# A change to a kernel

A Trainium2 kernel in raw Bass. Each change is traced through the code before it is run; then its result is given, and at the end why.

## The inputs

From the reference program:

~~~python
kernel_name = 'mk_adj_preln_d4_adj_512_a4b08d'
~~~

The reference program's inputs, by name, type and shape:

~~~text
x: float32 [2708, 512]
adj: float32 [2708, 2708]
L0_gnn_W: float32 [512, 512]
L0_gnn_a: float32 [1024, 1]
L0_gnn_wtrans: float32 [1024, 512]
L1_gnn_W: float32 [512, 512]
L1_gnn_a1: float32 [64, 8]
L1_gnn_a2: float32 [64, 8]
L1_gnn_a_ln: float32 [64]
L1_gnn_b_ln: float32 [64]
L2_gnn_W: float32 [512, 512]
L3_gnn_weight: float32 [512, 512]
L3_gnn_bias: float32 [512]
L3_gnn_node_w: float32 [512, 1]
L3_gnn_edge_w: float32 [512, 512]
~~~

## The kernel

This version passes the check below. Parts that the changes do not touch are left out, as marked.

~~~python
from contextlib import ExitStack
import concourse.bass as bass
from concourse import mybir
F32 = mybir.dt.float32
F16 = mybir.dt.float16
BF16 = mybir.dt.bfloat16
ALU = mybir.AluOpType
ACT = mybir.ActivationFunctionType
AXX = mybir.AxisListType.X
RMAX = bass.bass_isa.ReduceOp.max
RADD = bass.bass_isa.ReduceOp.add
P = 128
N = 2708
T = -(-N // P)
NP = T * P
LAST = N - (T - 1) * P
D = 512
KC = D // P
H = 8
DH = D // H
# ... lines 21 to 37 left out
class Kit:
    def __init__(self, nc, stack, prefix):
        self.nc, self.stack, self.prefix, self.semaphores = nc, stack, prefix, []
    def sb(self, name, shape, dt=F32, side=None):
        return self.stack.enter_context(self.nc.sbuf_tensor(f"{self.prefix}_{name}", [P] + list(shape), dt, side=side))
    def ps(self, name, shape, dt=F32):
        return self.stack.enter_context(self.nc.psum_tensor(f"{self.prefix}_{name}", [P] + list(shape), dt))
    def sems(self, names):
        made = [self.nc.alloc_semaphore(f"{self.prefix}_{n}") for n in names.split()]
        self.semaphores += made
        return made
# ... lines 49 to 105 left out
        last = pe.matmul(out, a_lo[:, k, :], b_hi[:, k, columns], start=False, stop=(k == KC - 1), skip_group_check=True)
# ... lines 107 to 174 left out
        for _ in self.atanh_steps(*of):
            pass
    def tanh(self, *of):
        for _ in self.tanh_steps(*of):
            pass
def answers(act, asked, answered, questions):
    for n, (out, function, of, scale) in enumerate(questions):
        act.wait_ge(asked, n + 1)
        act.activation(out, of, function, scale=scale).then_inc(answered, 1)
def setup(nc, dram, keep):
    with ExitStack() as stack:
        kit = Kit(nc, stack, "setup")
# ... lines 187 to 189 left out
            def _(sp):
                sp.dma_start(keep["ident"][:], dram["ident"]).then_inc(loaded, 16)
                sp.wait_ge(loaded, 16)
            @block.vector
            def _(dve):
                dve.wait_ge(loaded, 16)
                dve.tensor_copy(keep["ident16"][:], keep["ident"][:]).then_inc(made, 1)
            @block.gpsimd
            def _(pool):
                pool.memset(keep["ones16"][:], 1.0).then_inc(made, 1)
                pool.wait_ge(made, 2)
        kit.close()
def prep0(nc, dram, keep):
    with ExitStack() as stack:
        kit = Kit(nc, stack, "p0")
        x_all, h = kit.sb("x_all", [T, D]), kit.sb("h", [2, D])
# ... lines 206 to 234 left out
        aln, bln = w[:, 1, 2, 0:DH], w[:, 1, 2, DH:2 * DH]
# ... lines 236 to 239 left out
        with nc.Block() as block:
# ... lines 241 to 280 left out
            def _(act):
                def normalise(t, b):
# ... lines 283 to 285 left out
                    act.activation(h[:, b, :], flat(x_all[:, ds(t, 1), :]), ACT.Relu,
                                   bias=nmr[:, b:b + 1], scale=rstd[:, b:b + 1]).then_inc(h_ready, 1)
# ... lines 288 to 354 left out
            def _(pool):
                pool.memset(ones32[:], 1.0)
                pool.memset(hsum[:], 0.0).then_inc(zero_made, 1)
                pool.wait_ge(zero_made, 1)
                def add(t, b):
                    wait_count(pool, h_ready, t + 1, gate)
                    wait_count(pool, hsum_made, t + 2, gate)
                    pool.tensor_tensor(hsum[:], hsum[:], h[:, b, :], ALU.add).then_inc(hsum_made, 1)
                add(0, 0)
                add(1, 1)
                with pool.Fori(2, T - 1, 2) as t:
                    for b in range(2):
                        add(t + b, b)
# ... lines 368 to 436 left out
def attention0(nc, dram, keep):
    with ExitStack() as stack:
        kit = Kit(nc, stack, "m0")
# ... lines 440 to 445 left out
        vx, top, sign, one = kit.sb("vx", [2, 2, 2]), kit.sb("top", [2, 2]), kit.sb("sign", [2, 2]), kit.sb("one", [1])
# ... lines 447 to 471 left out
        with nc.Block() as block:
# ... lines 473 to 540 left out
            def _(pool):
                pool.memset(sign[:, 0, :], 1.0)
                pool.memset(sign[:, 1, :], -1.0)
                pool.memset(one[:], 1.0).then_inc(set_up, 1)
                pool.wait_ge(set_up, 1)
                for n, (to, r0, r1, value) in enumerate(((ones_packed, 0, 32, 1.0), (ones_packed, 32, 64, 0.0), (ones_packed, 64, P, 1.0),
                                                         (shrink, 0, 32, 1.0), (shrink, 32, 64, 1 / LS))):
                    pool.memset(to[r0:r1, :], value).then_inc(ones_made, 1)
                    pool.wait_ge(ones_made, n + 1)
                pool.memset(at16[:, 1, HJ - 1], 0.0)
                pool.memset(at32[:, 1, HJ - 1], 0.0).then_inc(blank_made, 1)
            @block.scalar
            def _(act):
# ... lines 554 to 563 left out
                def exp(m):
                    j = m % T
                    act.wait_ge(sc_made, m + 1)
                    if m >= RE:
                        act.wait_ge(pm_made, m - RE + 1)
                    act.activation(e[:, m % RE, 0], sc[:, m % RS, 0], ACT.Exp, bias=keep["v02"][:, j:j + 1])
                    act.activation(e[:, m % RE, 1], sc[:, m % RS, 1], ACT.Exp, bias=negv[:, j:j + 1], scale=-1.0).then_inc(e_made, 1)
# ... lines 571 to 589 left out
                def minus(ib, q):
# ... lines 591 to 597 left out
                def elu(ib):
                    act.wait_ge(iso_made, 2 * ib + 2)
                    act.activation(o[:], y[:], ACT.Exp, bias=one[:, 0:1]).then_inc(elu_made, 1)
# ... lines 601 to 643 left out
            def _(dve):
# ... lines 645 to 695 left out
                def plus(ib):
                    dve.wait_ge(x_in, 16 * (ib + 1))
                    dve.wait_ge(iso_made, 2 * ib + 2)
                    dve.scalar_tensor_tensor(x[:], y[:], -1.0, x[:], ALU.max, ALU.add).then_inc(plus_made, 1)
# ... lines 700 to 791 left out
            def _(pe):
# ... lines 793 to 796 left out
                def products(ib, j, q):
                    m, n = ib * T + j, 2 * ib + q
                    if j == 0:
# ... lines 800 to 803 left out
                        if ib >= 2 and q == 0:
                            pe.wait_ge(rden_made, ib - 1)
# ... lines 806 to 841 left out
def prep1(nc, dram, keep):
    with ExitStack() as stack:
        kit = Kit(nc, stack, "p1")
        x_all, h = kit.sb("x_all", [T, D]), kit.sb("h", [2, D])
# ... lines 846 to 861 left out
        x_in = kit.sems(" ".join(f"x_in{c}" for c in range(len(CHUNKS))))
        s = dict(zip("stats mv var std rstd nmr".split(), kit.sems("stats mv var std rstd nmr")))
        c_stored = kit.sems("c_stored0 c_stored1")
        (w_in, gate, v_in, link, h_ready, tp_ready, hi_ready, lo_done, prod_done, c_made, sq_made, ss_done,
         dots_done, sd_need, sd_made, g_made, g_all, e_need, e_made, up_ready, upt_made, upt_copied,
         rows_out, w2_in, w2_hi_made, w2_lo_made, w2_out) = kit.sems(
            "w_in gate v_in link h_ready tp_ready hi_ready lo_done prod_done c_made sq_made ss_done "
            "dots_done sd_need sd_made g_made g_all e_need e_made up_ready upt_made upt_copied rows_out w2_in w2_hi_made w2_lo_made w2_out")
        x_t = tiles(dram["x1"])
        with nc.Block() as block:
            @block.sync
            def _(sp):
                for ring in (lo_done, prod_done, c_made, sq_made, ss_done, dots_done):
# ... lines 875 to 877 left out
                for c, (t0, n) in enumerate(CHUNKS):
                    sp.dma_start(x_all[:, t0:t0 + n, :], x_t[:, t0:t0 + n, :]).then_inc(x_in[c], 16)
# ... lines 880 to 883 left out
                sp.dma_start(w2[:], dram["w2"].rearrange("(k p) n -> p k n", p=P)).then_inc(w2_in, 16)
                def store(t, b):
                    sp.wait_ge(c_made, done(t))
# ... lines 887 to 900 left out
            def _(act):
                def normalise(t, b):
                    act.wait_ge(s["nmr"], t + 1)
                    act.wait_ge(tp_ready, free(t))
                    act.activation(h[:, b, :], flat(x_all[:, ds(t, 1), :]), ACT.Relu,
                                   bias=nmr[:, b:b + 1], scale=rstd[:, b:b + 1]).then_inc(h_ready, 1)
# ... lines 907 to 910 left out
                def finish(t, b):
                    act.wait_ge(prod_done, done(t))
                    act.wait_ge(c_stored[b], 8 * (t - b) + 16)
                    act.activation(c_out[:, b, :], main[:, b, :], ACT.Copy, scale=1 / WS).then_inc(c_made, 1)
                    act.wait_ge(ss_done, free(t))
                    act.activation(sq[:, b, :], main[:, b, :], ACT.Square, scale=1 / WS).then_inc(sq_made, 1)
                def weights_2(k):
                    act.wait_ge(w2_in, 16)
# ... lines 919 to 923 left out
                act.activation(ss[:], ss[:], ACT.Sqrt, scale=1 / (DH - 1)).then_inc(sd_made, 1)
                act.wait_ge(e_need, 1)
                for n, (to, of, by) in enumerate(((d1, nv, -1.0), (d2, nv, -0.2), (f1, t1, 0.8), (f2, t2, -0.8))):
                    act.activation(to[:], of[:], ACT.Exp, scale=by).then_inc(e_made, 1)
            @block.tensor
            def _(pe):
                def transpose(t, b):
                    pe.wait_ge(h_ready, t + 1)
                    pe.wait_ge(lo_done, free(t))
                    for k in range(KC):
                        last = pe.transpose(tp[:, b, k, :], h[:, b, k * P:(k + 1) * P], keep["ident"][:])
                    last.then_inc(tp_ready, 1)
                def products(t, b):
                    pe.wait_ge(lo_done, done(t))
                    pe.wait_ge(sq_made, free(t))
                    split_product(pe, main[:, b, :], hT_hi[:, b], hT_lo[:, b], w_hi, w_lo, slice(0, D))
                    pe.wait_ge(dots_done, done(t - 1))
                    last = split_product(pe, small[:, b, 0:2 * H], hT_hi[:, b], hT_lo[:, b], w_hi, w_lo, slice(D, NX))
                    last.then_inc(prod_done, 1)
                pipeline(pe, (2, transpose), (1, products),
                         before=[(-1, lambda: pe.wait_ge(w_in, 32))])
                pe.wait_ge(up_ready, 1)
                for n in range(2):
                    last = pe.transpose(tp[0:4 * T, n, 0, :], t1[:, 4 * n:4 * n + 4, :].rearrange("p h t -> p (h t)"), keep["ident"][:])
                last.then_inc(upt_made, 1)
            @block.gpsimd
            def _(pool):
                pool.wait_ge(g_made, 1)
                pool.partition_all_reduce(gall[:], gm[:], P, RMAX).then_inc(g_all, 1)
            @block.vector
            def _(dve):
# ... lines 955 to 959 left out
                heads = lambda ap: ap.rearrange("p (h e) -> p h e", e=DH)
# ... lines 961 to 974 left out
                pipeline(dve, (0, dots), (2, split), (5, lambda t, b: moments(dve, t, b, x_all, stats, mv, std, s, gate)),
                         (4, lambda t, b: shift(dve, t, b, mv, std, rstd, nmr, h_ready, s, gate)), (0, sum_squares),
                         before=[(t0 - 6, lambda c=c: here(c)) for c, (t0, n) in enumerate(CHUNKS)]
# ... lines 978 to 1001 left out
                dve.wait_ge(e_made, 4)
# ... lines 1003 to 1006 left out
STEEP = 2.0 ** 80
LS = 2048.0
YW = DH + 1
BLOCKS = [(2 * i, min(2, IB - 2 * i)) for i in range(-(-IB // 2))]
def attention1(nc, dram, keep):
    with ExitStack() as stack:
        kit = Kit(nc, stack, "m1")
        NB, NPAIR = len(BLOCKS), T // 2
        ALL = H * NB
        RB, RA, RU = 4, 3, 3
        OWN = [(4, 9) if n % 2 == 0 else (6,) for n in range(NB - 1)] + [(1, 4, 6, 9)]
        asked = [(n, p) for n in range(NB) for p in range(NPAIR) if p not in OWN[n]]
# ... lines 1019 to 1025 left out
        nvs, ff, ison = kit.sb("nvs", [H, T]), kit.sb("ff", [H, T, 2]), kit.sb("ison", [T])
        aln, bln = kit.sb("aln", [DH]), kit.sb("bln", [DH])
# ... lines 1028 to 1033 stand in the diff
        acc = kit.ps("acc", [2, 4, 512])
        COPY = slice(32, 32 + LAST)
        r, f1, f2, d1, d2, nv = (keep[n] for n in ("r1", "f1", "f2", "d1", "d2", "nv"))
        iso = keep["iso"]
# ... lines 1038 to 1046 stand in the diff
            i0, nb = BLOCKS[n]
            return 2 * nb, 2 * i0
# ... lines 1049 to 1056 left out
        def made_by(a):
            k, i = divmod(a, len(asked))
            n, p = asked[i]
            return (k * NB + n) * T + 2 * p + 2
        def pack_y(eng, k):
            eng.wait_ge(neg_made, 2 * k + 2)
            eng.dma_start(y12[COPY, k % 2, T - 1, 0], y12[0:LAST, k % 2, T - 1, 1]).then_inc(y_packed, 16)
            eng.dma_start(y2[COPY, k % 2, T - 1, 0], y2[0:LAST, k % 2, T - 1, 1]).then_inc(y_packed, 16)
        with nc.Block() as block:
            @block.sync
            def _(sp):
                def load_c(k):
                    src = dram["c1"].rearrange("(t p) (k e) -> k p t e", p=P, e=DH)[k]
                    for hf in range(2):
                        sp.dma_start(c[:, k % 2, part(hf), 0:DH], src[:, part(hf), :]).then_inc(c_in[2 * (k % 2) + hf], 16)
                def load_u(g):
                    k, n = divmod(g, NB)
                    i0, nb = BLOCKS[n]
                    src = dram["rows1"].rearrange("(k t) p -> k (t p)", k=H)[k:k + 1, i0 * BW:(i0 + nb) * BW]
                    sp.dma_start(u[:, g % RU, 0:nb, :].rearrange("p n c -> p (n c)"), src.broadcast_to([P, nb * BW])).then_inc(u_in[g % RU], 16)
# ... lines 1077 to 1083 stand in the diff
                sp.dma_start(aln[:], dram["aln"].broadcast_to([P, DH])).then_inc(ln_in, 16)
                sp.dma_start(bln[:], dram["bln"].broadcast_to([P, DH])).then_inc(ln_in, 16)
                load_u(0)
                for i, (i0, nb) in enumerate(BLOCKS):
                    sp.dma_start(at[:, i0:i0 + nb], dram["at16"].rearrange("i p t c -> p i t c")[:, i0:i0 + nb]).then_inc(at_in[i], 16)
                    if i < 2:
                        load_u(i + 1)
# ... lines 1091 to 1111 stand in the diff
                        pool.wait_ge(mean_made, 2 * k)
# ... lines 1113 to 1118 stand in the diff
                    if k >= 2:
                        act.wait_ge(b_used, (k - 1) * NB * T)
                    act.activation(hi, yf[:, part(hf), :], ACT.Copy, scale=1 / LS).then_inc(yhi_made, 1)
                def low(g):
                    nt, t0 = size(g % NB)
# ... lines 1124 to 1126 left out
                    act.activation(lowp[:, 0:nt], acc_view(g, nt)[:, :, 1], ACT.Copy, scale=1 / LS).then_inc(low_made, 1)
                def compare(g, p):
                    k, n = divmod(g, NB)
                    a, nb = k * len(asked) + asked.index((n, p)), BLOCKS[n][1]
                    if a >= RA:
                        act.wait_ge(b_ready, made_by(a - RA))
                    if (g, p) == (0, NPAIR - 1):
                        act.wait_ge(nv_packed, 32)
                    for i in range(2):
                        act.activation(pair(above, a % RA, nb)[:, i], u[:, g % RU, 0:nb], ACT.Relu,
                                       bias=nvs[:, k, 2 * p + i:2 * p + i + 1], scale=STEEP).then_inc(above_made, 1)
                act.wait_ge(set_up, 1)
                for of in (nv, nvs):
                    act.dma_start(of[COPY, :, T - 1], of[0:LAST, :, T - 1], allow_slow_non_contiguous=True).then_inc(nv_packed, 16)
                split(0, 0, 0)
                split(0, 1, 0)
                for g in range(ALL):
                    k, n = divmod(g, NB)
                    act.wait_ge(u_in[g % RU], 16 * (g // RU + 1))
# ... lines 1146 to 1151 stand in the diff
                            split(k + 1, *SPLIT_AT[n, p])
                        if g == 0 and p in (2, 3):
# ... lines 1154 to 1160 stand in the diff
                    k, n = divmod(g, NB)
                    i0, nb = BLOCKS[n]
# ... lines 1163 to 1166 left out
                    if (n, p) in asked:
                        a = k * len(asked) + asked.index((n, p))
# ... lines 1169 to 1171 left out
                    else:
                        dve.wait_ge(u_in[g % RU], 16 * (g // RU + 1))
                        if (g, p) == (0, NPAIR - 1):
                            dve.wait_ge(nv_packed, 32)
# ... lines 1176 to 1179 left out
                def settle(g, p):
                    k, n = divmod(g, NB)
                    nt, t0 = size(n)
                    if p == 4:
                        dve.wait_ge(low_made, g + 1)
                        dve.tensor_tensor(both[:, 0:nt], acc_view(g, nt)[:, :, 0], lowp[:, 0:nt], ALU.add).then_inc(both_made, 1)
                    if p == 5:
                        dve.wait_ge(both_made, g + 1)
                        dve.tensor_tensor(both[:, 0:nt], both[:, 0:nt],
                                          ff[:, k, t0:t0 + nt, :].unsqueeze(3).broadcast_to([P, nt, 2, YW]), ALU.mult).then_inc(part_made, 1)
                    if p == 6:
                        dve.wait_ge(part_made, g + 1)
                        dve.tensor_tensor(num[:, 0:nt], both[:, 0:nt, 0], both[:, 0:nt, 1], ALU.add).then_inc(num_made, 1)
                    if p == 7:
                        dve.wait_ge(num_made, g + 1)
                        dve.tensor_scalar(den[:, 0:nt], num[:, 0:nt, DH], 1e-30, None, ALU.max).then_inc(den_made, 1)
                    if p == 8:
                        dve.wait_ge(den_made, g + 1)
                        dve.reciprocal(den[:, 0:nt], den[:, 0:nt]).then_inc(rden_made, 1)
                    if p == 9:
                        dve.wait_ge(rden_made, g + 1)
                        if g >= 2:
                            dve.wait_ge(y_out[g % 2], 16 * (g // 2))
                        dve.tensor_tensor(yo[:, g % 2, 0:nt], num[:, 0:nt, 0:DH], den[:, 0:nt].unsqueeze(2).broadcast_to([P, nt, DH]),
                                          ALU.mult).then_inc(yo_made, 1)
                    if p == 10:
# ... lines 1206 to 1211 stand in the diff
                    dve.tensor_tensor(half, half, over_tiles(r[:, k, part(hf)], DH), ALU.mult).then_inc(scaled, 1)
                def stretch(k, hf):
                    dve.wait_ge(scaled, 2 * k + hf + 1)
                    half = c[:, k % 2, part(hf), 0:DH]
                    dve.tensor_tensor(half, half, aln[:].unsqueeze(1).broadcast_to([P, HT, DH]), ALU.mult).then_inc(chat_made, 1)
                def weigh(k, n, hf):
# ... lines 1218 to 1220 left out
                    elif k > 0:
                        dve.wait_ge(c_made, 2 * k)
# ... lines 1223 to 1234 left out
                def sum_half(k, hf):
                    dve.wait_ge(chat_made, 2 * k + hf + 1)
                    dve.tensor_reduce(csp[:, hf, :], c[:, k % 2, part(hf), 0:DH].rearrange("p t e -> p e t"), AXX, ALU.add).then_inc(half_made, 1)
                def sum_head(k):
                    dve.wait_ge(half_made, 2 * k + 2)
                    if k > 0:
                        dve.wait_ge(cs_made, k)
                    dve.tensor_tensor(csp[:, 2, :], csp[:, 0, :], csp[:, 1, :], ALU.add).then_inc(csp_made, 1)
                def mean(k, hf):
                    dve.wait_ge(cs_made, k + 1)
                    dve.wait_ge(ylo_made, turn(k, 1, 1))
                    dve.tensor_tensor(yf[:, part(hf), 0:DH], cs[:].unsqueeze(1).broadcast_to([P, HT, DH]), over_tiles(ison[:, part(hf)], DH),
                                      ALU.mult).then_inc(mean_made, 1)
                def add_shift(k, hf):
                    dve.wait_ge(mean_made, 2 * k + hf + 1)
                    dve.tensor_tensor(yf[:, part(hf), 0:DH], yf[:, part(hf), 0:DH], bln[:].unsqueeze(1).broadcast_to([P, HT, DH]),
                                      ALU.add).then_inc(shifted, 1)
                def add_mean(k, hf):
                    dve.wait_ge(shifted, 2 * k + hf + 1)
                    half = c[:, k % 2, part(hf), 0:DH]
                    dve.tensor_tensor(half, half, yf[:, part(hf), 0:DH], ALU.add).then_inc(c_made, 1)
# ... lines 1256 to 1301 left out
                dve.tensor_copy(ff[:, :, :, 0], f1[:])
                dve.tensor_copy(ff[:, :, :, 1], f2[:])
# ... lines 1304 to 1310 stand in the diff
                stretch(0, 0)
                weigh(0, 0, 0)
# ... lines 1313 to 1318 left out
                for g in range(ALL):
                    k, n = divmod(g, NB)
                    if k == 0:
# ... lines 1322 to 1327 stand in the diff
                            prepare_rest_of_first(p)
# ... lines 1329 to 1336 stand in the diff
                    k, n = divmod(g, NB)
                    i0, nb = BLOCKS[n]
# ... lines 1339 to 1342 left out
                    for j in range(T):
# ... lines 1344 to 1347 left out
                        for q in range(2 * nb):
                            half = slice((q % 2) * P, (q % 2 + 1) * P)
                            full = acc_view(g, 2 * nb)[:, q]
                            if j == T - 1:
                                if n == 0 and q == 0:
                                    pe.wait_ge(y_packed, 32 * (k + 1))
# ... lines 1354 to 1398 left out
def factor_questions(ss, v):
    t1, ln, ee, un = (v[:, i, :] for i in (3, 5, 6, 7))
    return [(v[:, 1:3, :], ACT.Sqrt, ss, 1.0), (t1, ACT.Sqrt, t1, 1.0), (ln, ACT.Ln, ln, 1.0), (ee, ACT.Exp, un, -2.0)]
def hyperbolic(ch, ssq, v, gcol):
    hn, mn, t1, t2, ln, tt, ee, th, ga, co = (v[:, i, :] for i in range(10))
    ch.scale(ssq, ssq, 1e-20, ALU.max)
# ... lines 1405 to 1428 left out
def hyperbolic_questions(ssq, v):
    ln, tt, ee = (v[:, i, :] for i in (4, 5, 6))
    return [(v[:, 0:2, :], ACT.Sqrt, ssq, 1.0), (ln, ACT.Ln, ln, 1.0), (ee, ACT.Exp, tt, -2.0)]
def midpoint2(nc, dram, keep):
# ... lines 1433 to 1446 stand in the diff
        w = kit.sb("w", [KC, NX])
        w3_hi, w3_lo = keep["w3_hi"], keep["w3_lo"]
# ... lines 1449 to 1454 left out
        hi, lo = tp[:].rearrange("p b k c -> p b (k c)"), main
        xs_hi, xs_lo, gcol, factor = keep["xs_hi"], keep["xs_lo"], keep["gcol"], keep["factor"]
# ... lines 1457 to 1466 stand in the diff
         answered, gate, w_in, w_hi_made, w_lo_made, x_packed) = kit.sems(
            "prod_done half_used low_made nom_made sm_made acc_free nsq_made rel_made rsq_made ss_done link asked "
# ... lines 1469 to 1471 left out
        x_t, y_t = tiles(dram["x1"]), tiles(dram["y1"])
        both = lambda d: slice(2 * d, 2 * d + 2)
# ... lines 1474 to 1479 stand in the diff
                for q in range(2):
                    step(ib, q)
# ... lines 1482 to 1484 left out
        with nc.Block() as block:
            @block.sync
            def _(sp):
                for ring in (acc_free, nom_made, rsq_made, ss_done):
                    sp.sem_inc(ring, 2)
                for d in range(DUOS):
                    sp.dma_start(mx[:, both(d), :], y_t[:, both(d), :]).then_inc(y_in[d], 16)
                    sp.dma_start(x_all[:, both(d), :], x_t[:, both(d), :]).then_inc(x_in[d], 16)
                    if d == 1:
                        for i, part in enumerate((w2_hi, w2_lo)):
                            sp.dma_start(part, dram["w2s"][i]).then_inc(w2_in, 16)
                for half in range(2):
                    sp.dma_start(at[:, half], dram["at16"][0, :, half * HJ:(half + 1) * HJ, :]).then_inc(at_in[half], 16)
                sp.dma_start(w[:], dram["w3"].rearrange("(k p) n -> p k n", p=P)).then_inc(w_in, 16)
                def load(ib, half):
                    wait_count(sp, half_used, 2 * ib + half + 1, gate)
                    sp.dma_start(at[:, half], dram["at16"][ds(ib, 1), :, half * HJ:(half + 1) * HJ, :].rearrange(
                        "o p t c -> p (o t) c")).then_inc(at_in[half], 16)
                for half in range(2):
                    sp.sem_inc(half_used, 1)
                load(1, 0)
                load(1, 1)
                sp.dma_start(xs_hi[32:32 + LAST, T - 1, :], xs_lo[0:LAST, T - 1, :]).then_inc(x_packed, 16)
# ... lines 1508 to 1516 stand in the diff
                    pe.wait_ge(h_ready, t + 1)
# ... lines 1518 to 1571 left out
                def first():
                    transpose(0)
                    pe.wait_ge(w2_in, 32)
# ... lines 1575 to 1581 left out
                    for j, q in order:
                        first_block(j, q)
# ... lines 1584 to 1592 stand in the diff
                    act.activation(std[:, t0:t0 + n], std[:, t0:t0 + n], ACT.Sqrt).then_inc(std_made, 1)
                def normalise(t):
                    act.wait_ge(nmr_made, group_of(t) + 1)
                    if t >= 2:
                        act.wait_ge(tp_ready, t - 1)
                        act.wait_ge(hsq_made, t - 1)
                    act.activation(h[:, t % 2, :], x_all[:, t, :], ACT.Relu, bias=nmr[:, t:t + 1], scale=rstd[:, t:t + 1]).then_inc(h_ready, 1)
                    act.wait_ge(h_ready, t + 1)
                    act.activation(sq[:, t % 2, 0, :], h[:, t % 2, :], ACT.Square, accum_out=ssq[:, 0, t:t + 1]).then_inc(hsq_made, 1)
# ... lines 1602 to 1606 left out
                def finish(t):
                    act.wait_ge(mx_done, t + 1)
                    act.activation(mx[:, t, :], main[:, t % 2, :], ACT.Copy, scale=1 / WS).then_inc(mx_made, 1)
                    if t >= 2:
                        act.wait_ge(msq_made, t - 1)
                    act.activation(sq[:, t % 2, 1, :], main[:, t % 2, :], ACT.Square, scale=1 / WS,
                                   accum_out=ssq[:, 1, t:t + 1]).then_inc(msq_made, 1)
                questions = [question for of in batches for question in hyperbolic_questions(ssq[:, :, of], v[:, :, of])]
# ... lines 1615 to 1618 left out
                def tile(ib, q):
# ... lines 1620 to 1624 left out
                    act.wait_ge(ss_done, free(t))
                    act.activation(sq[:, q, 0, :], nom[:, q, :], ACT.Square).then_inc(nsq_made, 1)
# ... lines 1627 to 1657 stand in the diff
                        answer(n)
                    act.wait_ge(co_made, 1)
                    for t in range(EA, T):
                        act.activation(xs_hi[:, t, :], mx[:, t, :], ACT.Copy, scale=v[:, 9, t:t + 1]).then_inc(xhi_made, 1)
# ... lines 1662 to 1664 left out
                    for k in range(KC):
                        act.activation(w3_hi[:, k], w[:, k], ACT.Copy, scale=WS).then_inc(w_hi_made, 1)
# ... lines 1667 to 1681 stand in the diff
                        last = dve.bn_stats(stats[:, t, :], x_all[:, t, :])
                    last.then_inc(stats_made, 1)
                def aggregate(d):
                    dve.wait_ge(stats_made, d + 1)
                    for t in range(2 * d, 2 * d + 2):
                        last = dve.bn_aggr(mv[:, t, :], stats[:, t, :])
                    last.then_inc(mv_made, 1)
                def settle(d):
                    residual(d)
                    moments_of(d)
                    aggregate(d)
                def variance(g):
                    t0, n = GROUPS[g]
                    dve.wait_ge(mv_made, (t0 + n) // 2)
                    dve.tensor_scalar(std[:, t0:t0 + n], mv[:, t0:t0 + n, 1], 1e-5, None, ALU.add).then_inc(var_made, 1)
                def shift_of(g):
                    t0, n = GROUPS[g]
                    dve.wait_ge(std_made, g + 1)
                    dve.reciprocal(rstd[:, t0:t0 + n], std[:, t0:t0 + n]).then_inc(rstd_made, 1)
                    dve.wait_ge(rstd_made, g + 1)
                    dve.scalar_tensor_tensor(nmr[:, t0:t0 + n], mv[:, t0:t0 + n, 0], -1.0, rstd[:, t0:t0 + n],
                                             ALU.mult, ALU.mult).then_inc(nmr_made, 1)
# ... lines 1704 to 1706 left out
                def high_rows(t):
                    dve.tensor_scalar(xs_hi[:, t, :], mx[:, t, :], v[:, 9, t:t + 1], None, ALU.mult).then_inc(xhi_made, 1)
                def low_rows(t):
                    dve.wait_ge(xhi_made, t + 1)
                    dve.scalar_tensor_tensor(mx[:, t, :], mx[:, t, :], v[:, 9, t:t + 1], xs_hi[:, t, :],
                                             ALU.mult, ALU.subtract).then_inc(diff_made, 1)
                def scale_rows(t):
                    dve.wait_ge(diff_made, t + 1)
                    dve.tensor_scalar(xs_lo[:, t, :], mx[:, t, :], LS, None, ALU.mult).then_inc(xs_made, 1)
# ... lines 1716 to 1734 left out
                def factors():
                    dve.wait_ge(ss_done, done(T - 3))
                    dve.wait_ge(sm_made, T - 2)
                    ch = Chain(dve, link, asked, answered)
                    for _ in midpoint_factors(ch, sm[:, :, early], ss[:, :, early], v[:, :, early], factor[:, early]):
# ... lines 1740 to 1747 stand in the diff
                    shift_of(0)
                    variance(1)
# ... lines 1750 to 1778 stand in the diff
                        if EA <= t < EA + 5 and next(chains[0], "made") == "made":
                            dve.sem_inc(g_made, 1)
# ... lines 1781 to 1789 left out
                    dve.wait_ge(hsq_made, T)
# ... lines 1791 to 1808 left out
def prep3(nc, dram, keep):
    with ExitStack() as stack:
        kit = Kit(nc, stack, "p3")
        x_all, h, rel = keep["x_all"], kit.sb("h", [2, D]), keep["rel"]
# ... lines 1813 to 1820 left out
        one = kit.sb("one", [4, 1])
# ... lines 1822 to 1826 left out
        s = dict(zip("stats mv var std rstd nmr".split(), kit.sems("stats mv var std rstd nmr")))
        late_link, late_asked, late_answered = kit.sems("late_link late_asked late_answered")
        (gate, v_in, x_made, x_out, h_ready, tp_ready, hi_ready, lo_done, prod_done, s_hi_made, s_lo_done,
         e_hi_made, e_lo_done, nl_done, link, asked, answered, m_made, m_all, z_all) = kit.sems(
            "gate v_in x_made x_out h_ready tp_ready hi_ready lo_done prod_done s_hi_made s_lo_done "
            "e_hi_made e_lo_done nl_done link asked answered m_made m_all z_all")
        gm, gmall, gz, gzall = (one[:, i, :] for i in range(4))
        with nc.Block() as block:
            @block.sync
            def _(sp):
                for ring in (lo_done, prod_done, s_lo_done, e_lo_done, nl_done):
                    sp.sem_inc(ring, 2)
                sp.dma_start(valid[:], dram["valid"]).then_inc(v_in, 16)
                for c, (t0, n) in enumerate(CHUNKS):
                    sp.wait_ge(x_made, t0 + n)
                    sp.dma_start(tiles(dram["x3"])[:, t0:t0 + n, :], x_all[:, t0:t0 + n, :]).then_inc(x_out, 16)
                sp.wait_ge(x_out, 16 * len(CHUNKS))
            @block.gpsimd
            def _(pool):
                pool.wait_ge(m_made, 1)
                pool.partition_all_reduce(gmall, gm, P, RMAX).then_inc(m_all, 1)
                pool.wait_ge(answered, 1)
                pool.partition_all_reduce(gzall, gz, P, RADD).then_inc(z_all, 1)
            @block.scalar
            def _(act):
                def normalise(t, b):
                    act.wait_ge(s["nmr"], t + 1)
                    act.wait_ge(tp_ready, free(t))
                    act.activation(h[:, b, :], flat(x_all[:, ds(t, 1), :]), ACT.Relu,
                                   bias=nmr[:, b:b + 1], scale=rstd[:, b:b + 1]).then_inc(h_ready, 1)
                def high(t, b):
                    act.wait_ge(tp_ready, done(t))
                    act.wait_ge(prod_done, free(t))
                    act.activation(hT_hi[:, b], tp[:, b], ACT.Copy).then_inc(hi_ready, 1)
                def finish(t, b):
                    act.wait_ge(prod_done, done(t))
                    act.activation(flat(s_hi[:, ds(t, 1), :]), main[:, b, :], ACT.Copy, scale=1 / WS).then_inc(s_hi_made, 1)
                    act.activation(e_hi[:, :, ds(t * P, P)], edge[:, b], ACT.Copy, scale=1 / WS).then_inc(e_hi_made, 1)
                def answer(n):
                    out, function, of, scale = factor_questions(ss, v)[n]
                    act.wait_ge(late_asked, n + 1)
                    act.activation(out, of, function, scale=scale).then_inc(late_answered, 1)
                act.sem_inc(tp_ready, 2)
                pipeline(act, (2, high), (4, lambda t, b: root(act, t, b, std, s)), (3, normalise), (0, finish),
                         before=[(2 * n, lambda n=n: answer(n)) for n in range(4)])
                act.wait_ge(asked, 1)
                act.activation(ne[:], nl[:], ACT.Exp, accum_out=gz).then_inc(answered, 1)
            @block.tensor
            def _(pe):
                def transpose(t, b):
                    pe.wait_ge(h_ready, t + 1)
                    pe.wait_ge(lo_done, free(t))
                    for k in range(KC):
                        last = pe.transpose(tp[:, b, k, :], h[:, b, k * P:(k + 1) * P], keep["ident"][:])
                    last.then_inc(tp_ready, 1)
                def products(t, b):
                    pe.wait_ge(lo_done, done(t))
                    pe.wait_ge(s_lo_done, free(t))
                    split_product(pe, main[:, b, :], hT_hi[:, b], hT_lo[:, b], w_hi, w_lo, slice(0, D))
                    pe.wait_ge(e_lo_done, free(t))
                    for m in range(KC):
                        of = slice(D + m * P, D + (m + 1) * P)
                        for k in range(KC):
                            for n, (a, b_) in enumerate(((w_hi, hT_hi), (w_lo, hT_hi), (w_hi, hT_lo))):
                                pe.matmul(edge[:, b, m, :], a[:, k, of], b_[:, b, k, :], start=(m == 0 and k == 0 and n == 0),
                                          stop=(k == KC - 1 and n == 2), skip_group_check=True)
                    pe.wait_ge(nl_done, done(t - 1))
                    split_product(pe, small[:, b, 0:1], hT_hi[:, b], hT_lo[:, b], w_hi, w_lo, slice(2 * D, NX)).then_inc(prod_done, 1)
                pipeline(pe, (2, transpose), (1, products))
            @block.vector
            def _(dve):
                def residual(t, b):
                    x_t = flat(x_all[:, ds(t, 1), :])
                    dve.scalar_tensor_tensor(x_t, flat(rel[:, ds(t, 1), :]), keep["factor"][:, ds(t, 1)], x_t,
                                             ALU.mult, ALU.add).then_inc(x_made, 1)
                def statistics(t, b):
                    wait_count(dve, x_made, t + 1, gate)
                    moments(dve, t, b, x_all, stats, mv, std, s, gate)
# ... lines 1905 to 1918 left out
                pipeline(dve, (0, dots), (2, split), (6, residual), (5, statistics),
                         (4, lambda t, b: shift(dve, t, b, mv, std, rstd, nmr, h_ready, s, gate)), (0, low),
# ... lines 1921 to 1935 left out
def attention3(nc, dram, keep):
    with ExitStack() as stack:
        kit = Kit(nc, stack, "m3")
        CW, SB, RL, RX = 512, 3, 3, 3
# ... lines 1940 to 1944 left out
        GROUPS = [[(g, min(8, T - g)) for g in range(t, T, 8)] for t in range(T)]
        GBASE = [sum(len(GROUPS[i]) for i in range(t)) for t in range(T + 1)]
# ... lines 1947 to 1952 left out
        mx, nm, rs, co = kit.sb("mx", [2, 8]), kit.sb("nm", [2, 1]), kit.sb("rs", [2, 1]), kit.sb("co", [2, 1])
        x, bias = kit.sb("x", [RX, D]), kit.sb("bias", [D])
# ... lines 1955 to 1959 left out
        x_in, l_in, l_out, out_done = (kit.sems(" ".join(f"{n}{i}" for i in range(r)))
                                       for n, r in (("x_in", RX), ("l_in", 2), ("l_out", RL), ("out_done", RX)))
        (bias_in, a_in, at_in, am_made, tail_made, sc_made, tt_made, sc_used, maxt_made, lm_made, nm_made, nmb_made, mb_made, sub_made,
         expu_made, hiu_made, expl_made, hil_made, lou_made, lol_made, t_hi, t_lo, wt_hi, wt_lo, rsum_made, added, tree,
         link, acc_made, part_made, fin_made, s_packed) = kit.sems(
            "bias_in a_in at_in am_made tail_made sc_made tt_made sc_used maxt_made lm_made nm_made nmb_made mb_made sub_made "
            "expu_made hiu_made expl_made hil_made lou_made lol_made t_hi t_lo wt_hi wt_lo rsum_made added tree "
            "link acc_made part_made fin_made s_packed")
# ... lines 1968 to 2078 left out
            def _(pool):
                pool.memset(w_hi[:, N:NP], 0.0).then_inc(tail_made, 1)
# ... lines 2081 to 2374 left out
        kit = Kit(nc, stack, "keep")
# ... lines 2376 to 2447 left out
~~~

## The check

Each version is built for the chip and then run in the instruction-level simulator with its race detector on. The run must end, and the outputs must be finite and agree with the reference within bounds. A version can fail by a data race, a semaphore race, a deadlock, NaN or inf, wrong values, a read of memory that it has not written, or a refusal by the build. The simulator fills memory that was never written with NaN and refuses most reads of bytes that still belong to an earlier tile.

## Change 1, to the kernel above

~~~diff
--- before.py
+++ after.py
@@ -1028,6 +1028,7 @@
         above = kit.sb("above", [RA, 2, 2 * BW], BF16)
         b01 = kit.sb("b01", [RB, 2, 2 * BW], F16)
         lowp, both = kit.sb("lowp", [4, 2, YW]), kit.sb("both", [4, 2, YW])
+        minus = kit.sb("minus", [1])
         num, den, yo = kit.sb("num", [4, YW]), kit.sb("den", [4]), kit.sb("yo", [2, 4, DH])
         csp, cs = kit.sb("csp", [3, DH]), kit.sb("cs", [DH])
         HT = T // 2
@@ -1038,9 +1039,9 @@
         at_in, u_in, c_in, y_out = (kit.sems(n) for n in
                                     (" ".join(f"at_in{i}" for i in range(NB)), "u_in0 u_in1 u_in2", "c_in0 c_in1 c_in2 c_in3", "y_out0 y_out1"))
         (set_up, ln_in, scaled, shifted, ones_made, chat_made, yf_made, yhi_made, neg_made, ylo_made, above_made, b_ready, b_used, low_made, both_made,
-         part_made, num_made, den_made, rden_made, yo_made, y_made, csp_made, cs_made, mean_made, c_made, half_made, nv_packed, y_packed) = kit.sems(
+         part_made, num_made, den_made, rden_made, yo_made, y_made, csp_made, cs_made, mean_made, c_made, half_made, nv_packed, y_packed, minus_made, e_made, eone_made) = kit.sems(
             "set_up ln_in scaled shifted ones_made chat_made yf_made yhi_made neg_made ylo_made above_made b_ready b_used low_made both_made "
-            "part_made num_made den_made rden_made yo_made y_made csp_made cs_made mean_made c_made half_made nv_packed y_packed")
+            "part_made num_made den_made rden_made yo_made y_made csp_made cs_made mean_made c_made half_made nv_packed y_packed minus_made e_made eone_made")
         def acc_view(g, nt):
             return acc[:, g % 2, 0:nt, 0:4 * YW].rearrange("p t (l y e) -> p t l y e", l=2, y=2)
         def size(n):
@@ -1077,7 +1078,7 @@
                 def store_y(g):
                     k, n = divmod(g, NB)
                     nt, t0 = size(n)
-                    sp.wait_ge(y_made, g + 1)
+                    sp.wait_ge(eone_made, g + 1)
                     sp.dma_start(dram["y1"].rearrange("(t p) (k e) -> k p t e", p=P, e=DH)[k, :, t0:t0 + nt, :],
                                  yo[:, g % 2, 0:nt, :]).then_inc(y_out[g % 2], 16)
                 load_c(0)
@@ -1091,21 +1092,24 @@
                     if i == 1:
                         load_c(1)
                 for g in range(ALL):
-                    if g > 0:
-                        store_y(g - 1)
+                    if g > 1:
+                        store_y(g - 2)
                     if g % NB == NB - 1 and g // NB + 1 < H:
                         pack_y(sp, g // NB + 1)
                     if g > 0 and g % NB == 0 and g // NB + 1 < H:
+                        sp.wait_ge(y_made, g)
                         load_c(g // NB + 1)
                     if g + RU < ALL:
                         sp.wait_ge(b_ready, (g + 1) * T)
                         load_u(g + RU)
+                store_y(ALL - 2)
                 store_y(ALL - 1)
                 for out in y_out:
                     sp.wait_ge(out, 16 * (ALL // 2))
             @block.gpsimd
             def _(pool):
                 pool.memset(c[:, :, :, DH:YW], 1.0).then_inc(ones_made, 1)
+                pool.memset(minus[:], -1.0).then_inc(minus_made, 1)
                 for k in range(H):
                     pool.wait_ge(csp_made, k + 1)
                     if k > 0:
@@ -1113,6 +1117,11 @@
                     pool.partition_all_reduce(cs[:], csp[:, 2, :], P, RADD).then_inc(cs_made, 1)
             @block.scalar
             def _(act):
+                def exp(g):
+                    nt, t0 = size(g % NB)
+                    act.wait_ge(y_made, g + 1)
+                    act.wait_ge(minus_made, 1)
+                    act.activation(num[:, 0:nt, 0:DH], yo[:, g % 2, 0:nt], ACT.Exp, bias=minus[:, 0:1]).then_inc(e_made, 1)
                 def split(k, n, hf):
                     hi = y12[:, k % 2, part(hf), 0, 0, :] if n == 0 else y2[:, k % 2, part(hf), 0, :]
                     act.wait_ge(yf_made, turn(k, n, hf))
@@ -1146,6 +1155,8 @@
                     for p in range(NPAIR):
                         if (n, p) in asked:
                             compare(g, p)
+                        if p == 1 and g > 1:
+                            exp(g - 2)
                         if p == 4 and g > 0:
                             low(g - 1)
                         if k + 1 < H and (n, p) in SPLIT_AT:
@@ -1154,7 +1165,9 @@
                             split(0, p - 2, 1)
                         if (g, p) == (0, 8):
                             pack_y(act, 0)
+                exp(ALL - 2)
                 low(ALL - 1)
+                exp(ALL - 1)
             @block.vector
             def _(dve):
                 def make(g, p):
@@ -1206,6 +1219,10 @@
                         dve.wait_ge(yo_made, g + 1)
                         dve.wait_ge(c_made, 2 * k + 2)
                         dve.tensor_tensor(yo[:, g % 2, 0:nt], yo[:, g % 2, 0:nt], c[:, k % 2, t0:t0 + nt, 0:DH], ALU.add).then_inc(y_made, 1)
+                def elu(g):
+                    nt, t0 = size(g % NB)
+                    dve.wait_ge(e_made, g + 1)
+                    dve.scalar_tensor_tensor(yo[:, g % 2, 0:nt], num[:, 0:nt, 0:DH], 1.0, yo[:, g % 2, 0:nt], ALU.min, ALU.max).then_inc(eone_made, 1)
                 def normalise(k, hf):
                     dve.wait_ge(c_in[2 * (k % 2) + hf], 16 * (k // 2 + 1))
                     half = c[:, k % 2, part(hf), 0:DH]
@@ -1304,7 +1321,7 @@
                 dve.tensor_scalar(d1[:], d1[:], LS, None, ALU.mult)
                 dve.tensor_scalar(d2[:], d2[:], LS, None, ALU.mult)
                 dve.wait_ge(ln_in, 32)
-                dve.tensor_scalar(bln[:], bln[:], 2.0, -1.0, ALU.mult, ALU.add).then_inc(set_up, 1)
+                dve.tensor_scalar(bln[:], bln[:], 2.0, 1.0, ALU.mult, ALU.add).then_inc(set_up, 1)
                 dve.wait_ge(set_up, 1)
                 dve.wait_ge(ones_made, 1)
                 normalise(0, 0)
@@ -1322,6 +1339,8 @@
                         dve.wait_ge(at_in[n], 16)
                     for p in range(NPAIR):
                         make(g, p)
+                        if g > 1 and p == 3:
+                            elu(g - 2)
                         if g > 0:
                             settle(g - 1, p)
                         if g == 0:
@@ -1329,8 +1348,10 @@
                         complete(k, n, p)
                         if k + 1 < H:
                             prepare(k + 1, n, p)
+                elu(ALL - 2)
                 for p in range(4, NPAIR):
                     settle(ALL - 1, p)
+                elu(ALL - 1)
             @block.tensor
             def _(pe):
                 for g in range(ALL):
@@ -1433,14 +1454,14 @@
     with ExitStack() as stack:
         kit = Kit(nc, stack, "m2")
         HJ, EA = T // 2, 12
-        GROUPS = [(0, 2), (2, 2), (4, 8), (12, 10)]
+        GROUPS = [(0, 2), (2, 2), (4, 4), (8, 6), (14, 8)]
         x_all, rel, at = keep["x_all"], keep["rel"], keep["at_first"]
         mx = rel
         h = kit.sb("h", [2, D])
         hT_hi, hT_lo = kit.sb("hT_hi", [2, KC, P], F16), kit.sb("hT_lo", [2, KC, P], F16)
         stats, mv = kit.sb("stats", [T, 6]), kit.sb("mv", [T, 2])
         std, rstd, nmr = kit.sb("std", [T]), kit.sb("rstd", [T]), kit.sb("nmr", [T])
-        ssq, one = kit.sb("ssq", [2, T]), kit.sb("one", [1])
+        ssq = kit.sb("ssq", [2, T])
         v = kit.sb("v", [10, T])
         lowp, nom = h, kit.sb("nom", [2, D])
         NX = 2 * D + 1
@@ -1457,10 +1478,10 @@
         DUOS = T // 2
         y_in, x_in = (kit.sems(" ".join(f"{n}{d}" for d in range(DUOS))) for n in ("y_in", "x_in"))
         at_in = kit.sems("at_in0 at_in1")
-        (w2_in, one_made, plus_made, el_made, x_made, stats_made, mv_made, var_made, std_made, rstd_made, nmr_made, h_ready, hsq_made,
+        (w2_in, x_made, stats_made, mv_made, var_made, std_made, rstd_made, nmr_made, h_ready, hsq_made,
          tp_ready, hi_ready, lo_made, mx_done, mx_made, msq_made, link2, asked2, answered2, co_made, xhi_made, diff_made, xs_made,
          g_made, g_ones) = kit.sems(
-            "w2_in one_made plus_made el_made x_made stats_made mv_made var_made std_made rstd_made nmr_made h_ready hsq_made "
+            "w2_in x_made stats_made mv_made var_made std_made rstd_made nmr_made h_ready hsq_made "
             "tp_ready hi_ready lo_made mx_done mx_made msq_made link2 asked2 answered2 co_made xhi_made diff_made xs_made "
             "g_made g_ones")
         (prod_done, half_used, low_made, nom_made, sm_made, acc_free, nsq_made, rel_made, rsq_made, ss_done, link, asked,
@@ -1474,6 +1495,7 @@
         group_of = lambda t: [t0 <= t < t0 + n for t0, n in GROUPS].index(True)
         duos_of = lambda g: range(GROUPS[g][0] // 2, (GROUPS[g][0] + GROUPS[g][1]) // 2)
         X_AT = range(EA + 5, T)
+        SETTLE_AT = (0, 1, 2, 3, 4, 6, 7, 8, 9)
         def loop_blocks(eng, step, first, between):
             first()
             with eng.Fori(1, IB - 1) as ib:
@@ -1508,9 +1530,6 @@
                 with sp.Fori(2, IB) as ib:
                     load(ib, 0)
                     load(ib, 1)
-            @block.gpsimd
-            def _(pool):
-                pool.memset(one[:], 1.0).then_inc(one_made, 1)
             @block.tensor
             def _(pe):
                 def transpose(t):
@@ -1584,9 +1603,6 @@
                 loop_blocks(pe, tile, first, lambda: None)
             @block.scalar
             def _(act):
-                def exp(d):
-                    act.wait_ge(plus_made, d + 1)
-                    act.activation(mx[:, both(d), :], mx[:, both(d), :], ACT.Exp, bias=one[:, 0:1]).then_inc(el_made, 1)
                 def root_of(g):
                     t0, n = GROUPS[g]
                     act.wait_ge(var_made, g + 1)
@@ -1627,31 +1643,22 @@
                     act.wait_ge(rel_made, t + 1)
                     act.activation(sq[:, q, 1, :], flat(rel[:, ds(t, 1), :]), ACT.Square).then_inc(rsq_made, 1)
                 def first():
-                    act.wait_ge(one_made, 1)
-                    for d in range(2):
-                        exp(d)
                     root_of(0)
                     normalise(0)
                     normalise(1)
                     root_of(1)
-                    for d in duos_of(2)[:2]:
-                        exp(d)
                     high(0)
                     for t in range(T):
                         if t + 2 < T:
                             if t + 2 == GROUPS[2][0]:
                                 root_of(2)
-                            if t + 3 == GROUPS[3][0]:
-                                root_of(3)
+                            for g in (3, 4):
+                                if t + 3 == GROUPS[g][0]:
+                                    root_of(g)
                             normalise(t + 2)
                         if t + 1 < T:
                             high(t + 1)
                         finish(t)
-                        if t == 0:
-                            for d in duos_of(2)[2:]:
-                                exp(d)
-                        if 2 <= t < 2 + len(duos_of(3)):
-                            exp(duos_of(3)[t - 2])
                         if t - EA in range(3):
                             answer(t - EA)
                     for n in range(3, 6):
@@ -1667,15 +1674,11 @@
                 loop_blocks(act, tile, first, lambda: answers(act, asked, answered, factor_questions(ss[:, :, early], v[:, :, early])))
             @block.vector
             def _(dve):
-                def plus(d):
+                def residual(d):
                     dve.wait_ge(y_in[d], 16)
                     dve.wait_ge(x_in[d], 16)
                     dve.scalar_tensor_tensor(x_all[:, both(d), :], mx[:, both(d), :], -1.0, x_all[:, both(d), :],
-                                             ALU.max, ALU.add).then_inc(plus_made, 1)
-                def residual(d):
-                    dve.wait_ge(el_made, d + 1)
-                    dve.scalar_tensor_tensor(x_all[:, both(d), :], mx[:, both(d), :], 1.0, x_all[:, both(d), :],
-                                             ALU.min, ALU.add).then_inc(x_made, 1)
+                                             ALU.add, ALU.add).then_inc(x_made, 1)
                 def moments_of(d):
                     dve.wait_ge(x_made, d + 1)
                     for t in range(2 * d, 2 * d + 2):
@@ -1740,8 +1743,6 @@
                         pass
                 def first():
                     dve.memset(gcol[:, :, 2], 1.0).then_inc(g_ones, 1)
-                    for d in range(2):
-                        plus(d)
                     settle(0)
                     variance(0)
                     settle(1)
@@ -1750,29 +1751,22 @@
                     dve.wait_ge(g_ones, 1)
                     dve.memset(gcol[32:64, T - 1, 2:3], 0.0).then_inc(g_ones, 1)
                     shift_of(1)
-                    for d in duos_of(2):
-                        plus(d)
                     split(0)
                     ch = Chain(dve, link2, asked2, answered2)
                     chains = [hyperbolic(ch, ssq[:, :, of], v[:, :, of], gcol[:, of]) for of in batches]
                     rows_made = 0
                     for t in range(T):
+                        if t == GROUPS[2][0] - 2:
+                            shift_of(2)
                         if t + 1 < T:
                             split(t + 1)
-                        if t < 2:
-                            for d in duos_of(2)[2 * t:2 * t + 2]:
-                                settle(d)
-                        if t == 1:
-                            variance(2)
-                            shift_of(2)
-                        if 2 <= t < 2 + len(duos_of(3)):
-                            plus(duos_of(3)[t - 2])
-                        if 4 <= t < 4 + len(duos_of(3)):
-                            settle(duos_of(3)[t - 4])
-                        if t == 3 + len(duos_of(3)):
-                            variance(3)
-                        if t == 4 + len(duos_of(3)):
-                            shift_of(3)
+                        if t in SETTLE_AT:
+                            settle(2 + SETTLE_AT.index(t))
+                        for g in (2, 3, 4):
+                            if t == SETTLE_AT[GROUPS[g][0] // 2 + GROUPS[g][1] // 2 - 3]:
+                                variance(g)
+                            if g > 2 and t == GROUPS[g][0] - 3:
+                                shift_of(g)
                         if t == EA:
                             dve.wait_ge(msq_made, EA)
                             dve.wait_ge(hsq_made, EA)
~~~

### Trace

1. The diff, hunk by hunk.
- attention1 buffers and semaphores: new SBUF `minus` [1], new semaphores `minus_made`, `e_made`, `eone_made`.
- SP: `store_y` waits on `eone_made`; the stores trail by two blocks instead of one; `load_c` gains `wait_ge(y_made, g)`; two tail stores.
- Pool: memset of `minus` to -1.
- ACT: `exp(g)` reads `yo[:, g % 2]` and writes `num`. It is called at p == 1 for g-2, then at the tail for ALL-2 and ALL-1.
- DVE: `elu(g)` reads `num` and `yo` and writes `yo`, at p == 3 for g-2, then at the tail. The `bln` constant goes from -1 to +1.
- midpoint2: GROUPS becomes five groups. `one`, `plus`, both `exp` uses and the Pool block go. `residual` becomes mx - 1 + x. `SETTLE_AT` drives a new DVE schedule, and ACT roots groups 2, 3 and 4.

2. Arithmetic. Before, y1 held y-1, and the sum was max(y-1,-1) + x + min(exp(y),1), which is x + ELU(y). Now `yo` holds z = y+1, and `exp` with bias -1 gives exp(y) in `num`. `elu` computes max(min(exp(y),1), z): y+1 for y > 0, exp(y) for y < 0. That is ELU+1, and `residual` adds -1. `bln` enters `c` once through `add_shift`, so its constant moves y by exactly 2. The values agree, and exp sees the same argument as before, so no new overflow appears.

3. Operands. `num[:, 0:nt, 0:DH]` and `yo[:, g % 2, 0:nt]` are both [P, nt, 64] in SBUF, and the bias is a [P, 1] fp32 column. The Pool memset writes `minus`, and `act.wait_ge(minus_made, 1)` precedes its read. `scalar_tensor_tensor` has two equal-shaped fp32 SBUF inputs, both from partition 0. `minus` holds 4 bytes per partition in m1; m2 shrinks.

4. `num` has one slot: can ACT overwrite it while DVE needs it? In iteration g, `exp(g-2)` waits `y_made` >= g-1, raised by settle(g-2, 10). DVE had already waited `den_made` and `yo_made` for that block, so both reads of `num` are complete. `num` is rewritten next by settle(g-1, 6) in iteration g. Before that, at p == 3, DVE executes `dve.wait_ge(e_made, g - 1)` inside elu(g-2), so the ACT write precedes the DVE write. elu's own read comes earlier on DVE; p = 5 and 6 also wait for `both_made` and `part_made`, raised by DVE instructions behind elu. The Trainium skill's PSUM page calls the VectorE queue strict FIFO. The next `exp(g-1)` waits `y_made` >= g, raised well after elu(g-2).

5. Tail, g = 48. ACT: exp(46) waits `y_made` 47, from iteration 47 at p 10. Then low(47), then exp(47) waits 48. DVE: elu(46) waits `e_made` 47, settle(47, 4..10) follows, then elu(47) waits 48. elu(46) reads `num` before settle(47, 6) writes it, and exp(46) stands before low(47), so settle(47, 4), which waits low, is not blocked. No cycle.

6. `yo` has two slots. settle(g-1, 9) in iteration g writes slot (g-1)%2 after `y_out` reaches 16*((g-1)//2), which includes store(g-3). That store waits `eone_made` >= g-2, so exp(g-3) and elu(g-3) are done. First case: settle(2, 9), DVE iteration 3, needs store(0). SP issues it at g = 2 once elu(0) ran in DVE iteration 2, p 3. SP reaches g = 2 after `b_ready` >= 2T. Middle case: settle(19, 9) in iteration 20 needs 16*9, stores 1 to 17; SP issues store(17) at g = 19, after elu(17). SP stores 0..45 in the loop, then 46 and 47. That makes 24 per slot, matching 16 * (ALL // 2).

7. Can SP's order stall `u` or `c`? At SP iteration g the first wait is now met at DVE iteration g, p 3, earlier than the old p 10. load_u(g+3) still waits for `b_ready`. load_c overwrites the previous head's slot; settle(g-1, 10) reads it last in this group, and the added `sp.wait_ge(y_made, g)` restores the guard that store_y(g-1) used to carry. `pack_y` keeps its own `neg_made` wait; at g = 6m+5 the preceding store already proves block 6m+3 settled, past head m-1's end.

8. Can ACT and DVE deadlock at p 1 and p 3? ACT issues compare(g, 0) and compare(g, 1) where asked, then exp(g-2), whose wait is met by DVE iteration g-1. For DVE to finish that iteration it needs only the compares of g-1 and low(g-2), both earlier on ACT. DVE in iteration g reaches p 3 needing compares up to p 3. compare(g, 2) and (g, 3) sit behind exp(g-2) but need only earlier `b_ready` from pairs three asks back. Nothing points backwards.

9. midpoint2 schedule. Groups cover 2+2+4+6+8 = 22 tiles. SETTLE_AT settles duos 2..10 at t = 0,1,2,3,4,6,7,8,9. variance indices: g = 2 gives index 1, t = 1 (duo 3 settled, `mv_made` 4); g = 3 gives 4, t = 4 (duo 6, needs 7); g = 4 gives 8, t = 9 (duo 10, needs 11). Each follows its settle in the same trip.

10. Does shift_of(2) at t = 2 meet ACT? ACT t = 2 runs root_of(2), which needs `var_made` 3 from DVE t = 1, then normalise(4), which needs `nmr_made` 3, then high(3). Suspicion: split(3), if it needs high(3), would block DVE before the shift. The line `if t == GROUPS[2][0] - 2: shift_of(2)` stands before split(t + 1), so nmr is made first. split's body is left out.

11. Groups 3 and 4. ACT roots group 3 at t = 5 and needs variance from DVE t = 4. DVE shifts at t = 5 after split(6); ACT then does normalise(7) of group 2 and high(6) without group 3. normalise(8) comes at ACT t = 6. Group 4: root at t = 11, variance at 9, shift at 11 after split(12), normalise(14) at ACT t = 12. The opening also holds: root_of(0), normalise(0), normalise(1), root_of(1) against settle/variance/shift for groups 0 and 1. DVE's wait for `msq_made` 12 at t = 12 follows ACT's finish(11).

12. Removed waits. `el_made` and `plus_made` went with the in-place exp of `mx`. `residual` now waits `y_in[d]` and `x_in[d]` directly. ACT's finish(t) overwrites `mx[:, t]`; normalise(t) waited for the nmr of its group, hence for `mv_made` and `x_made` of that duo, so the read of y is done. The store of y1 to DRAM is complete before m2, since SP waits on `y_out` at the end. `one` has no remaining printed reader in m2.

13. Weighing. No fault was found. The riskiest access is ACT's write of the single-slot `num`, closed by `act.wait_ge(y_made, g + 1)` on one side and `dve.wait_ge(e_made, g + 1)` before settle(g+1, 6) on the other. The next risk is shift_of(2), closed by its place before split. The remaining risk lies in left-out lines. The forecast is a pass.

Verdict before the run: it passes the check (chance of passing: 88 in 100).

### Result

The version passed the check. It also gave the right result on a Trainium2 chip.

## Why change 1 passed

A near version failed with a data race:

~~~text
RaceCondition: Single-core race (core 0)
READ(m1_c) without proper synchronization with prior op WRITE(m1_c) that updates m1_c_in1 to 32, but this READ only waited on m1_c_in1 >= 16 since its last clear or decrement (220 increments before that are not counted). The prior op is SDMA packets on HWDGE queue of SP (qSPDynamicHW) engines 0,1,2,3,4,5,6,7,8,9,10,11,12,13,14,15 (#229 on engine 0).
Prior Instruction I-14062 :  SP DMACopy out=[dt.float32@m1_c_set+715:[[2860, 128], [65, 11], [1, 64]]] in=[dt.float32@c1_set+721024:[[512, 128], [65536, 11], [1, 64]]] queue=qSPDynamicHW mode=Copy oob_is_err=True cce_op=AluOpType.bypass single_packet=False ant_dge_precooked=True  update:S[m1_c_in1]+=16
[cut]
~~~

From that version to this one:

~~~diff
--- before.py
+++ after.py
@@ -1098,4 +1098,5 @@
                         pack_y(sp, g // NB + 1)
                     if g > 0 and g % NB == 0 and g // NB + 1 < H:
+                        sp.wait_ge(y_made, g)
                         load_c(g // NB + 1)
                     if g + RU < ALL:
@@ -1650,5 +1651,7 @@
                     for t in range(T):
                         if t + 2 < T:
-                            for g in (2, 3, 4):
+                            if t + 2 == GROUPS[2][0]:
+                                root_of(2)
+                            for g in (3, 4):
                                 if t + 3 == GROUPS[g][0]:
                                     root_of(g)
@@ -1754,4 +1757,6 @@
                     rows_made = 0
                     for t in range(T):
+                        if t == GROUPS[2][0] - 2:
+                            shift_of(2)
                         if t + 1 < T:
                             split(t + 1)
@@ -1759,6 +1764,7 @@
                             settle(2 + SETTLE_AT.index(t))
                         for g in (2, 3, 4):
-                            if t == GROUPS[g][0] - 3:
+                            if t == SETTLE_AT[GROUPS[g][0] // 2 + GROUPS[g][1] // 2 - 3]:
                                 variance(g)
+                            if g > 2 and t == GROUPS[g][0] - 3:
                                 shift_of(g)
                         if t == EA:
~~~

The easiest place to break was the refill of `c`. `load_c(g // NB + 1)` at a head boundary overwrites the slot of the head just finished, and `settle(g - 1, 10)` still adds `c[:, k % 2, t0:t0 + nt, 0:DH]` into `yo`. Earlier, `store_y(g - 1)` made SP wait for `y_made >= g` before that load. The change trails stores by two, so `store_y(g - 2)` only proves `eone_made >= g - 1`. The added `sp.wait_ge(y_made, g)` puts the old guard back.

The near version lacks that line. The other lines that differ move `root_of`, `variance` and `shift_of` in `midpoint2`, which do not touch `c` in `attention1`, so they do not bear on this race. Its message fits g = 6: the write brings `m1_c_in1` to 32, and source offset 721024 = 11 * 65536 + 2 * 64, which is `load_c(2)`, second half. The destination offset 715 = 11 * 65 lies in slot 0. The reader had waited only for 16, so it belongs to head 0. It is likely `settle(5, 10)`, which reads tiles 20 and 21; the message is cut before naming it.

The deciding rule comes from the code and the message: a DMA refill of a slot that another engine reads must be ordered behind the last reader, here by SP's wait on that reader's increment, `y_made >= g`. The single-slot `num` is held by `act.wait_ge(y_made, g + 1)` and by elu's `dve.wait_ge(e_made, g + 1)`. The chip result was right for this version; no chip result is given for the near version.

The trace in hindsight. Step 7 decided it: it names `settle(g-1, 10)` as the last reader and the added wait as the restored guard. The near run bears out the need for the wait, though its message is cut before it names the reader. Step 1 miscounts with "both `exp` uses": the diff removes four calls of `exp` in midpoint2, which changes nothing in the argument. Step 8 has a false "only": "For DVE to finish that iteration it needs only the compares of g-1 and low(g-2)". DVE iteration g-1 also needs `e_made >= g - 2` from exp(g-3) when g >= 3, and `y_out` from SP at p 9 when g >= 4. exp(g-3) stands at p 1 of ACT iteration g-1, and the store needs only earlier blocks, so no cycle follows. Steps 10 and 11 lean on `split` and `high`, whose bodies are left out; the pass settles that this order does not hang.

To carry over. When a store is made to trail by one more block, list what else its wait guarded on that queue, here the refill of `c`, and check that the last reader's semaphore is still waited on before the load.
